# A change to a kernel

A Trainium2 kernel in raw Bass. Each change is traced through the code before it is run; then its result is given, and at the end why.

## The inputs

From the reference program:

~~~python
kernel_name = 'mk_seq_preln_d2_jaxref_r8_5d52ce'
~~~

The reference program's inputs, by name, type and shape:

~~~text
L0_attn_x: float32 [2, 512, 512]
L0_attn_wq: float32 [512, 512]
L0_attn_bq: float32 [512]
L0_attn_wk: float32 [512, 128]
L0_attn_bk: float32 [128]
L0_attn_wv: float32 [512, 128]
L0_attn_bv: float32 [128]
L0_ffn_w1: float32 [1376, 512]
L0_ffn_w2: float32 [1376, 512]
L0_ffn_w3: float32 [512, 1376]
L1_attn_W_in: float32 [2048, 512]
L1_attn_conv_w: float32 [1024, 4]
L1_attn_conv_b: float32 [1024]
L1_attn_Wx: float32 [64, 1024]
L1_attn_dt_ln_w: float32 [32]
L1_attn_b_ln_w: float32 [16]
L1_attn_c_ln_w: float32 [16]
L1_attn_Wdt: float32 [1024, 32]
L1_attn_dt_bias: float32 [1024]
L1_attn_A: float32 [1024, 16]
L1_attn_D_param: float32 [1024]
L1_attn_W_out: float32 [512, 1024]
L1_ffn_base_w: float32 [512, 512]
L1_ffn_base_b: float32 [512]
L1_ffn_A: float32 [64, 512]
L1_ffn_B: float32 [16, 512, 64]
L1_ffn_router_w: float32 [16, 512]
~~~

## The kernel

This version passes the check below. Parts that the changes do not touch are left out, as marked.

~~~python
from contextlib import ExitStack
import numpy as np
import concourse.bass as bass
from concourse import mybir
F32 = mybir.dt.float32
BF16 = mybir.dt.bfloat16
U32 = mybir.dt.uint32
ALU = mybir.AluOpType
ACT = mybir.ActivationFunctionType
AXX = mybir.AxisListType.X
P = 128
NB, S, E = 2, 512, 512
NT = NB * S // P
TS_ = S // P
EC = E // P
BANK = 512
H, KV, HD = 32, 8, 16
REP = H // KV
GC = (REP + 1) * HD
QK = KV * GC
NG = NB * KV
PARTS = 6
KROWS = PARTS * HD
HF = 1376
# ... lines 25 to 45 stand in the diff
UNITS = DC * NB * NS
NE, RR = 16, 64
LC = RR + NE
NF4 = np.array([-1.0, -0.6961928009986877, -0.5250730514526367, -0.39491748809814453, -0.28444138169288635,
# ... lines 50 to 52 left out
EDGES = (NF4[:-1] + NF4[1:]) * np.float32(0.5)
STEPS = NF4[1:] - NF4[:-1]
# ... lines 55 to 70 left out
SIGNS = sign_args()
CONSTS = {}
def constants():
    at, parts = 0, []
# ... lines 75 to 88 left out
    for part in range(3):
# ... lines 90 to 98 left out
    put("edge_bias", np.tile(np.array([c for _, c in SIGNS], np.float32), (P, 1)))
# ... lines 100 to 104 left out
def build(nc, x, cst, wqkv, bqkv, w1, w2, w3, w_in, conv, wx, lnw, wdt, acol, w_out, base_w, base_b, lora_a, lora_b, out):
    ctx = ExitStack()
    with ctx:
        sem = lambda name: ctx.enter_context(nc.semaphore(name))
        arena = ctx.enter_context(nc.sbuf_tensor("arena", [P, 53200], F32))
        psum = ctx.enter_context(nc.psum_tensor("psum", [P, 8 * BANK], F32))
        def at(off, n, rows=P):
            return arena[0:rows, off:off + n]
        def at16(off, n, rows=P):
            return arena[0:rows, off:off + n // 2].bitcast(BF16)
        def bank(b, n=1, rows=P):
            return psum[0:rows, b * BANK:(b + n) * BANK]
# ... lines 117 to 119 left out
        C = at(8192, NCST)
        const = lambda name, rows=P: C[0:rows, CONSTS[name][0]:CONSTS[name][0] + CONSTS[name][1]]
# ... lines 122 to 129 left out
        R0 = small + 144 + 1024
# ... lines 131 to 151 left out
        TMP = at(o, TS_ * REP * HD).rearrange("p (t j d) -> p t j d", t=TS_, j=REP); o += TS_ * REP * HD
        assert o <= 39460, o
        o = R0
        HT = at(o, NH * NB * S).rearrange("p (h t) -> p h t", h=NH); o += NH * NB * S
# ... lines 156 to 176 stand in the diff
        U = at(R0, DC * NB * S).rearrange("p (c t) -> p c t", c=DC)
        GS = at(R0 + 8192, DC * NB * S).rearrange("p (c t) -> p c t", c=DC)
        CR = at(R0 + 16384, NS * NB * S).rearrange("p (n t) -> p n t", n=NS)
        CV = at(49192, 2 * NB * S).rearrange("p (k t) -> p k t", k=2)
# ... lines 181 to 189 left out
        PN = at(o + 3072, NB * S, SP_)
        WB = at16(o + 4096, 3 * NB * S, SP_).rearrange("p (k t) -> p k t", k=3)
# ... lines 192 to 198 left out
        SPL = at(o + 1024, 2 * S).rearrange("p (k t) -> p k t", k=2)
# ... lines 200 to 209 left out
        BB = at(o, E); o += E
        LG = at(o, NT * LC).rearrange("p (i n) -> p i n", i=NT); o += NT * LC
        PB = at(o, NT * NE).rearrange("p (i n) -> p i n", i=NT); o += NT * NE
        OH1 = at(o, NT * NE).rearrange("p (i n) -> p i n", i=NT); o += NT * NE
        OH2 = at(o, NT * NE).rearrange("p (i n) -> p i n", i=NT); o += NT * NE
# ... lines 215 to 221 stand in the diff
        ZT = at(o, 2 * NE * RR).rearrange("p (k c n) -> p k c n", k=2, c=8); o += 2 * NE * RR
        assert o <= R0 + 32768
        ld_x = [sem("ld_x0"), sem("ld_x1")]
        ld_const, ld_qkv, ld_w3, ld_wi, ld_scan, ld_wo, ld_moe = (
            sem(n) for n in ("ld_const", "ld_qkv", "ld_w3", "ld_wi", "ld_scan", "ld_wo", "ld_moe"))
        ld_w12 = [sem("ld_w12_%d" % k) for k in range(4)]
        init_done = sem("init_done")
        ln_var, ln_rstd, ln_xn, ln_tr, ln_ev = (sem(n) for n in ("ln_var", "ln_rstd", "ln_xn", "ln_tr", "ln_ev"))
        qkv_done, rope_read, rope_done, v_done = (sem(n) for n in ("qkv_done", "rope_read", "rope_done", "v_done"))
        sk_ready, sk_tr, qt_ev = (sem(n) for n in ("sk_ready", "sk_tr", "qt_ev"))
        max_ps, max_read, ms_ready, mt_tr, mt_ev, ld_rows = (
# ... lines 233 to 240 stand in the diff
            sem(n) for n in ("u_ps", "conv_done", "u_done", "g_ps", "gs_done", "ssm_ps", "ss_ev", "sq_done",
                             "ms_ps", "rr_done", "pn_done"))
        pick_done, bs_done, c_ps, c_ev_act, c_ev_dve = (
            sem(n) for n in ("pick_done", "bs_done", "c_ps", "c_ev_act", "c_ev_dve"))
        dt_ps, sp_done, mx_done, d_done, du_done = (sem(n) for n in ("dt_ps", "sp_done", "mx_done", "d_done", "du_done"))
        b_ps, da_done, dbu_done, scan_done, g_done, ysum, y_read, y_done = (
            sem(n) for n in ("b_ps", "da_done", "dbu_done", "scan_done", "g_done", "ysum", "y_read", "y_done"))
        abs_done = sem("abs_done")
        wo_ps, x_scan = sem("wo_ps"), sem("x_scan")
        lg_ps, lg_ev, lg_sub, lg_exp, route_done, z_done, z_tr, z_ev, out_ps, out_done, st_out = (
            sem(n) for n in ("lg_ps", "lg_ev", "lg_sub", "lg_exp", "route_done", "z_done", "z_tr", "z_ev", "out_ps",
                             "out_done", "st_out"))
        bias_done = sem("bias_done")
        dve_step, act_step, pool_step = sem("dve_step"), sem("act_step"), sem("pool_step")
# ... lines 255 to 258 left out
            def step(self, ins):
                self.n += 1
                ins.then_inc(self.s, 1)
                return self.n
            def wait(self, n=None):
                self.eng.wait_ge(self.s, self.n if n is None else n)
# ... lines 265 to 280 stand in the diff
            sp.dma_start(C, cst).then_inc(ld_const, 16)
            xv = x.rearrange("(i p) e -> p i e", p=P)
            sp.dma_start(X[:, 0:TS_, :], xv[:, 0:TS_, :]).then_inc(ld_x[0], 16)
            sp.dma_start(WQ, wqkv.rearrange("(c p) n -> p c n", p=P)).then_inc(ld_qkv, 16)
            sp.dma_start(BQ, bqkv.broadcast_to([P, 768])).then_inc(ld_qkv, 16)
            sp.dma_start(X[:, TS_:NT, :], xv[:, TS_:NT, :]).then_inc(ld_x[1], 16)
            def load_w12(h):
                n = ht_rows(h)
                sp.dma_start(WR[0:n, h % RING, 0, :], w1[h * P:h * P + n, :]).then_inc(ld_w12[h % RING], 16)
                sp.dma_start(WR[0:n, h % RING, 1, :], w2[h * P:h * P + n, :]).then_inc(ld_w12[h % RING], 16)
# ... lines 291 to 295 left out
            for g in range(NG):
                sp.wait_ge(mt_ev, g + 1)
                for m in range(2):
                    for j in range(REP):
                        sp.dma_start(QT[KROWS + m:KROWS + m + 1, g % 4, j, :],
                                     MTS[REP * m + j:REP * m + j + 1, g % 2, :]).then_inc(ld_rows, 16)
            for h in range(RING, NH):
# ... lines 303 to 311 stand in the diff
            sp.dma_start(LW, lnw).then_inc(ld_scan, 16)
            sp.dma_start(WD, wdt).then_inc(ld_scan, 16)
            sp.wait_ge(y_done, UNITS // NS // 2)
            sp.dma_start(WO, w_out.rearrange("(c p) n -> p c n", p=P)).then_inc(ld_wo, 16)
            sp.wait_ge(g_done, UNITS)
            sp.dma_start(BF, lora_b.rearrange("(c p) n -> p c n", p=P)).then_inc(ld_moe, 16)
            sp.dma_start(BW, base_w.rearrange("(c p) n -> p c n", p=P)).then_inc(ld_moe, 16)
            sp.dma_start(LA, lora_a.rearrange("(c p) n -> p c n", p=P)).then_inc(ld_moe, 16)
            sp.dma_start(BB, base_b.broadcast_to([P, E])).then_inc(ld_moe, 16)
            ov = out.rearrange("(i p) e -> p i e", p=P)
            for i in range(NT):
                sp.wait_ge(out_done, i + 1)
                sp.dma_start(ov[:, i, :], X[:, i, :]).then_inc(st_out, 16)
            sp.wait_ge(st_out, 16 * NT)
        @block.vector
        def _(dve):
            own = Steps(dve, dve_step)
            def statistics(k, half):
                tiles = range(TS_ * half, TS_ * half + TS_)
                if k == 0:
# ... lines 332 to 338 stand in the diff
                    n = own.step(V.bn_stats(ST6[:, i, :], X[:, i, :]))
                for i in tiles:
                    own.wait(n - TS_ + 1 + i % TS_)
                    m = own.step(V.bn_aggr(MV[:, i, :], ST6[:, i, :]))
                own.wait(m)
                V.tensor_scalar(VARE[:, tiles[0]:tiles[0] + TS_], MV[:, tiles[0]:tiles[0] + TS_, 1], 1e-5, None,
                                ALU.add).then_inc(ln_var, 1)
            def normalise(k, tiles=range(NT)):
                for i in tiles:
# ... lines 348 to 351 left out
                    V.tensor_scalar(XN[:, i % 2, :], X[:, i, :], MV[:, i, 0:1], RSTD[:, i:i + 1],
                                    ALU.subtract, ALU.mult).then_inc(ln_xn, 1)
# ... lines 354 to 384 left out
            def w3_prepare(part):
                blocks = W3F.rearrange("p (n k) -> p n k", k=BLK)
                if part < 2:
                    half = slice(43 * part, 43 * part + 43)
# ... lines 389 to 399 left out
                else:
                    half = slice(43 * (part - 3), 43 * (part - 3) + 43)
                    own.wait()
                    V.tensor_tensor(blocks[:, half], blocks[:, half],
                                    AM3[:, 3, half].unsqueeze(2).broadcast_to([P, 43, BLK]), ALU.mult).then_inc(w3_v, 1)
            def prepare(h):
                n = ht_rows(h)
                am = AM[0:n, h % RING]
                raw = WR[0:n, h % RING].rearrange("p w e -> p (w e)").rearrange("p (b k) -> p b k", k=BLK)
                dve.wait_ge(ld_w12[h % RING], 32 * (h // RING + 1))
                if h >= RING:
                    dve.wait_ge(dq_done, 2 * (h - RING + 1))
                own.step(V.tensor_reduce(am[:, 0, :], raw, AXX, ALU.max, apply_absolute_value=True))
                own.wait()
                own.step(V.tensor_scalar(am[:, 1, :], am[:, 0, :], 0.0, None, ALU.is_equal))
                own.wait()
                own.step(V.tensor_tensor(am[:, 2, :], am[:, 0, :], am[:, 1, :], ALU.add))
                own.wait()
                V.reciprocal(am[:, 3, :], am[:, 2, :]).then_inc(am_done, 1)
            def first_tile():
                dve.wait_ge(am_done, 1)
# ... lines 421 to 427 stand in the diff
                    prepare(0)
                    first_tile()
                if i >= 3:
# ... lines 431 to 444 left out
            def finish(g):
# ... lines 446 to 453 left out
                V.tensor_tensor(TMP, o_ps[:, :, :, 0:HD],
                                REC.unsqueeze(3).broadcast_to([P, TS_, REP, HD]), ALU.mult).then_inc(et_used, 1)
                dve.wait_ge(et_used, g + 1)
                xs = X[:, TS_ * b:TS_ * b + TS_, REP * HD * kv:REP * HD * kv + REP * HD]
                V.tensor_tensor(xs, xs, TMP.rearrange("p t j d -> p t (j d)"), ALU.add).then_inc(x_attn, 1)
            for n in range(-3, NG + 2):
                for t in range(TS_):
# ... lines 461 to 467 left out
                    if n == NG - 1:
                        if t == 0:
                            statistics(1, 0)
                        else:
# ... lines 472 to 537 stand in the diff
                    w = W3G[:, g, h * P:h * P + n].rearrange("p (b k) -> p b k", k=BLK // 2)
# ... lines 539 to 576 stand in the diff
            for c in range(DC):
                dve.wait_ge(u_ps, c + 1)
                if c >= 2:
                    dve.wait_ge(u_done, c - 1)
                ps = bank(0, 2).rearrange("p (b t) -> p b t", b=NB)
# ... lines 582 to 594 left out
            V.tensor_copy(PICK, const("pick", SP_).unsqueeze(2).broadcast_to([SP_, NS, P])).then_inc(pick_done, 1)
# ... lines 596 to 600 left out
            for dst, a in ((CS, 64), (BS, RK)):
                src, hi, mid, res = (t[a:a + NS] for t in (PN, WB[:, 0], WB[:, 1], RES2))
# ... lines 603 to 681 left out
            r8 = lambda q: R8[:, q, :]
            rb = lambda a, n: a.unsqueeze(2).broadcast_to([P, NT, n])
# ... lines 684 to 686 left out
            V.tensor_tensor(PB, LG[:, :, RR:LC], rb(r8(0), NE), ALU.subtract).then_inc(lg_sub, 1)
# ... lines 688 to 701 left out
            own.step(V.tensor_tensor(r8(3), V8[:, :, 0], V8[:, :, 1], ALU.add))
            own.wait()
            own.step(V.tensor_scalar(r8(0), r8(3), 1e-6, None, ALU.add))
            own.wait()
            own.step(V.reciprocal(r8(1), r8(0)))
# ... lines 707 to 719 stand in the diff
            def low_rank(i):
                if i >= 2:
                    dve.wait_ge(z_tr, i - 1)
                V.tensor_tensor(Z[:, i % 2], PB[:, i, :].unsqueeze(2).broadcast_to([P, NE, RR]),
                                LG[:, i, 0:RR].unsqueeze(1).broadcast_to([P, NE, RR]), ALU.mult).then_inc(z_done, 1)
# ... lines 725 to 732 left out
        def _(pool):
            own = Steps(pool, pool_step)
            def rstd(k):
                for half in range(2):
                    pool.wait_ge(ln_var, 2 * k + half + 1)
                    G_.tensor_tensor(RSTD[:, TS_ * half:TS_ * half + TS_], VARE[:, TS_ * half:TS_ * half + TS_],
                                     const("mhalf"), ALU.pow).then_inc(ln_rstd, 1)
            pool.wait_ge(ld_const, 16)
# ... lines 741 to 762 stand in the diff
                sk = SK[:, g % 2]
                q, k = sk[:, :, 0:REP], sk[:, :, REP]
                if part == 0:
# ... lines 766 to 781 left out
                else:
# ... lines 783 to 787 left out
                    G_.tensor_copy(k[:, :, 2, :], LO[:, :, REP]).then_inc(sk_ready, 1)
# ... lines 789 to 798 left out
            for n in range(-3, NG + 1):
                for t in range(TS_):
                    if n + 4 < NG:
                        stack(n + 4, t)
                    sums(early(SLOT(n, t)), early(SLOT(n, t) + 1))
                if 0 <= n + 2 < NG:
# ... lines 805 to 811 stand in the diff
                if k >= 2:
                    pool.wait_ge(dbu_done, NS * (k - 1))
                G_.tensor_tensor(DU[:, k % 2, :], D[:, k % 2, :], U[:, k // NB, k % NB * S:k % NB * S + S], ALU.mult)\
                  .then_inc(du_done, 1)
            def times_gate(k):
                pool.wait_ge(y_read, k + 1)
                g = GS[:, k // NB, k % NB * S:k % NB * S + S]
                G_.tensor_tensor(g, g, YT, ALU.mult).then_inc(y_done, 1)
# ... lines 820 to 822 left out
            for m in range(UNITS):
# ... lines 824 to 831 left out
                G_.tensor_tensor(G[:, m % GN, :], HS[m % 4], CR[:, m % NS, b * S:b * S + S], ALU.mult).then_inc(g_done, 1)
# ... lines 833 to 835 left out
        def _(act):
# ... lines 837 to 849 left out
            def exps(step, q):
# ... lines 851 to 853 left out
                act.wait_ge(st_ps, n + 1)
                A.activation(PR[:, step % 3, 2 * q:2 * q + 2, :],
                             bank(2 + 2 * q, 2).rearrange("p (j t) -> p j t", j=2), ACT.Exp, scale=HD ** -0.5)\
# ... lines 857 to 890 stand in the diff
                        exps(TS_ * n + t, 0)
                    signs(early(SLOT(n, t)), early(SLOT(n, t) + 1))
                    if t == 1 and 0 <= n + 1 < NG:
# ... lines 894 to 900 left out
                    if t == 0:
                        if n >= 1:
                            act.wait_ge(pv_done, TS_ * n)
# ... lines 904 to 936 stand in the diff
                A.activation(U[:, c, :], CV[:, c % 2, :], ACT.Silu).then_inc(u_done, 1)
                act.wait_ge(g_ps, c + 1)
                A.activation(GS[:, c, :], bank(2, 2), ACT.Silu).then_inc(gs_done, 1)
            act.wait_ge(ssm_ps, 1)
            A.activation(SQ, bank(4, 2)[0:SP_], ACT.Square).then_inc(sq_done, 1)
            A.activation(SS, bank(4, 2)[0:SP_], ACT.Copy).then_inc(ss_ev, 1)
# ... lines 943 to 945 left out
            A.activation(RMS, RMS, ACT.Exp, scale=-0.5).then_inc(rr_done, 1)
            def softplus(k, part):
                buf = SPL[:, k % 2, :]
                if part == 0:
# ... lines 950 to 952 left out
                    A.activation(buf, bank(6 + k % 2), ACT.Abs, bias=CP[:, k // NB, 5:6]).then_inc(abs_done, 1)
# ... lines 954 to 992 left out
        def _(pe):
# ... lines 994 to 1014 left out
            used = {"mt": 0, "qt": 0, "et": 0}
# ... lines 1016 to 1019 left out
            def turn_stack(g, r):
# ... lines 1021 to 1023 left out
                dst = bank(7)[0:KROWS].bitcast(BF16)
# ... lines 1025 to 1052 left out
            def values(step):
                g, t = step // TS_, step % TS_
                pe.wait_ge(exp_done, 2 * step + 2)
                if t == 0 and g:
                    pe.wait_ge(os_ev, g)
                for j in range(REP):
                    mm = T.matmul(bank(6)[32 * j:32 * j + 32], V1[:, TS_ * (g // KV) + t, g % KV, :],
                                  PR[:, step % 3, j, :], start=(t == 0), stop=(t == TS_ - 1))
                mm.then_inc(pv_done, 1)
# ... lines 1062 to 1087 left out
            pe.wait_ge(os_ev, NG)
            transpose_ln(1)
            def turn_w12(h):
                n = ht_rows(h)
                for w in range(2):
# ... lines 1093 to 1099 stand in the diff
            def turn_w3(p):
                n = ht_rows(p)
                pe.wait_ge(w3_dq, p + 1)
                if p >= 2:
                    pe.wait_ge(w3_ev, p - 1)
                for j in range(2):
                    for r in range(2):
                        mm = T.transpose(bank(p % 2)[0:n, (2 * j + r) * P:(2 * j + r) * P + P],
                                         W3R[:, j, r, p * P:p * P + n], ident)
                mm.then_inc(w3_tr, 1)
            def out_part(rng, i):
                k, (lo, hi) = NT * rng + i, Y_RANGES[rng]
                pe.wait_ge(ht_done, 2 * hi)
                pe.wait_ge(w3_ev, hi)
                if k == 0:
                    pe.wait_ge(ln_ev, 2 * NT)
                if k >= 2:
                    pe.wait_ge(x_ffn, k - 1)
                for h in range(lo, hi):
                    n = ht_rows(h)
                    mm = T.matmul(bank(6 + k % 2), HT[0:n, h, i * P:i * P + P], DQ3[0:n, h, :],
                                  start=(h == lo), stop=(h == hi - 1))
                mm.then_inc(y_ps, 1)
            for h in range(NH):
                n = ht_rows(h)
                turn_w12(h)
                pe.wait_ge(dq_ev, 2 * (h + 1))
                if h == 0:
                    pe.wait_ge(ln_ev, 2 * NT)
                for b in range(NB):
                    if h:
                        pe.wait_ge(ht_done, 2 * (h - 1) + b + 1)
                    for w in range(2):
                        for c in range(EC):
# ... lines 1134 to 1149 stand in the diff
            def to_ssm(c):
                pe.wait_ge(u_done, c + 1)
                for b in range(NB):
                    mm = T.matmul(bank(4 + b)[0:SP_], WX[:, c, :], U[:, c, b * S:b * S + S], start=(c == 0), stop=(c == DC - 1))
                if c == DC - 1:
                    mm.then_inc(ssm_ps, 1)
            for c in range(DC):
                for half in range(2):
                    if c:
                        pe.wait_ge((conv_done, gs_done)[half], c)
# ... lines 1160 to 1163 left out
                    mm.then_inc((u_ps, g_ps)[half], 1)
# ... lines 1165 to 1289 left out
~~~

## The check

Each version is built for the chip and then run in the instruction-level simulator with its race detector on. The run must end, and the outputs must be finite and agree with the reference within bounds. A version can fail by a data race, a semaphore race, a deadlock, NaN or inf, wrong values, a read of memory that it has not written, or a refusal by the build. The simulator fills memory that was never written with NaN and refuses most reads of bytes that still belong to an earlier tile. The race detector takes semaphore waits and drains, with what follows from them, as order. Queue order serves between TensorE's matmuls and transposes, except in the row-tile case below; on another engine it does not order a compute instruction's write after an earlier compute instruction's read, whatever the distance. It also counts as data races, when nothing orders them, two engines on one PSUM bank and 32-partition quadrant, reads included; two matmuls from different row tiles of one tiling mode into one bank and quadrant; and two Pool instructions in which different Q7 cores both read or both write the same 16 partitions, the cores being counted from each operand's start partition. A wait on an engine's compute instruction covers its earlier compute instructions. Most reads of SBUF or PSUM bytes last written under another tensor's name are refused, padding included.

## Change 1, to the kernel above

~~~diff
--- before.py
+++ after.py
@@ -25,21 +25,20 @@
 NH = -(-HF // P)
 BLK = 64
 EDGES_N = 15
-W1, W2, W3 = range(3)
-SIGN_TILES = (2, 4, 6, 8, 10)
-PIECES = [(W1, 0), (W2, 0), (W3, 0), (W3, 1), (W3, 2), (W3, 3), (W2, 2), (W3, 4), (W2, 4), (W3, 5), (W2, 6), (W3, 6),
-          (W3, 7), (W2, 8), (W3, 8), (W2, 10), (W3, 9), (W3, 10)]
-SIGN_STEPS = EDGES_N * len(PIECES)
-EARLY_MAX = 82
-by_vector = lambda h: 0 if h == 0 else 1 if h in SIGN_TILES else 2
-W3_AFTER = {0: (0, 1), 1: (2, 3), 3: (4,), 4: (5,), 6: (6,), 8: (7,), 9: (8,), 10: (9, 10)}
-STEPS_BY = [80, 98, 114, 141, 154, 180, 193, 221, 234, 257, 270]
-for h_, by in enumerate(STEPS_BY):
-    assert h_ not in SIGN_TILES or by >= EDGES_N * (PIECES.index((W2, h_)) + 1)
-    assert all(by + 13 >= EDGES_N * (PIECES.index((W3, p)) + 1) for p in W3_AFTER.get(h_, ()))
-Y_RANGES = ((0, 4), (4, 8), (8, NH))
-Y_AFTER = {4: [(0, i) for i in range(0, 4)], 6: [(0, i) for i in range(4, 8)], 8: [(1, i) for i in range(0, 4)]}
-Y_LAST = [(1, i) for i in range(4, 8)]
+W12, W3 = range(2)
+PAIRS = [tuple(range(p, min(p + 2, NH))) for p in range(0, NH, 2)]
+EARLY = [(W12, 0), (W3, 0), (W3, 1)]
+LATE = [(W12, h) for h in range(1, NH)] + [(W3, k) for k in range(2, len(PAIRS))]
+EARLY_STEPS = EDGES_N * len(EARLY)
+LATE_STEPS = EDGES_N * len(LATE)
+LATE_END = {unit: EDGES_N * (k + 1) for k, unit in enumerate(LATE)}
+LATE_END[(W12, 0)] = 0
+W3_EARLY_AFTER = {0: (0, 1), 1: (2, 3)}
+Y_RANGES = ((0, 4), (4, 8), (8, 10), (10, NH))
+NR = len(Y_RANGES)
+Y_AFTER = {4: [(0, i) for i in range(0, 2)], 5: [(0, i) for i in range(2, 4)], 6: [(0, i) for i in range(4, 6)],
+           7: [(0, i) for i in range(6, 8)]}
+Y_W3 = {3: 1, 4: 2, 5: 3}
 DI, NS, RK, KC = 1024, 16, 32, 4
 DC = DI // P
 SP_ = 80
@@ -156,21 +155,22 @@
         DQ3 = at(o, NH * E).rearrange("p (h e) -> p h e", h=NH); o += NH * E
         DQT = at(o, 2 * 2 * E).rearrange("p (k w c h) -> p k w c h", k=2, w=2, c=EC); o += 2 * 2 * E
         SG = at(o, NB * S); o += NB * S
-        NTB = at(o, 2 * 2 * E).rearrange("p (k n) -> p k n", k=2); o += 4 * E
-        NACC = at(o, 2 * E); o += 2 * E
+        NMARK = 4
+        MARK = at(o, NMARK * 2 * E).rearrange("p (k n) -> p k n", k=NMARK); o += NMARK * 2 * E
+        NACC = at(o, 2 * 2 * E).rearrange("p (k n) -> p k n", k=2); o += 4 * E
         DQ = at(o, 2 * 2 * E).rearrange("p (k w e) -> p k w e", k=2, w=2); o += 4 * E
         assert o <= 39460, o
         AM3 = at(39460, 4 * 86).rearrange("p (q n) -> p q n", q=4)
         AMX = at(39804, 172).rearrange("p (g b) -> p g b", g=4)
-        W3A = at(39976, 2 * BANK).rearrange("p (k n) -> p k n", k=2)
+        EACC = [at(39976, 2 * BANK), at(R0 + 11008, 2 * BANK)]
+        EMARK = at(R0, 4 * BANK).rearrange("p (k n) -> p k n", k=2)
         W3F = at(41000, 4 * HF)
         W3R = at(41000, 4 * HF).rearrange("p (j r h) -> p j r h", j=2, r=2)
         W3G = at(41000, 4 * HF).rearrange("p (g h) -> p g h", g=4)
         RING = 4
         WR = at(46504, RING * 2 * E).rearrange("p (k w e) -> p k w e", k=RING, w=2)
         o = 46504 + RING * 2 * E
-        W3M = at(o, 2 * BANK).rearrange("p (k n) -> p k n", k=2); o += 2 * BANK
-        W3T = at(o, 2 * BANK).rearrange("p (k n) -> p k n", k=2); o += 2 * BANK
+        ETERM = at(o, 4 * BANK).rearrange("p (k n) -> p k n", k=2); o += 4 * BANK
         AM = at(o, RING * 4 * 16).rearrange("p (k q n) -> p k q n", k=RING, q=4); o += RING * 64
         assert o <= 53200, o
         WI = at(41000, EC * 2 * DI).rearrange("p (c n) -> p c n", c=EC)
@@ -215,7 +215,7 @@
         V8 = at(o, NT * 8).rearrange("p (i n) -> p i n", i=NT); o += NT * 8
         I8 = at(o, NT * 8).bitcast(U32).rearrange("p (i n) -> p i n", i=NT); o += NT * 8
         IF = at(o, NT * 2).rearrange("p (i n) -> p i n", i=NT); o += NT * 2
-        W12 = at(o, NT * 2).rearrange("p (i n) -> p i n", i=NT); o += NT * 2
+        ROUTE_W = at(o, NT * 2).rearrange("p (i n) -> p i n", i=NT); o += NT * 2
         R8 = at(o, 4 * NT).rearrange("p (q i) -> p q i", q=4); o += 4 * NT
         Z = at(o, 2 * NE * RR).rearrange("p (k e r) -> p k e r", k=2, e=NE)
         ZF = at(o, 2 * NE * RR).rearrange("p (k c n) -> p k c n", k=2, c=8); o += 2 * NE * RR
@@ -233,8 +233,9 @@
             sem(n) for n in ("max_ps", "max_read", "ms_ready", "mt_tr", "mt_ev", "ld_rows"))
         st_ps, exp_done, pv_done, os_ev, et_tr, et_used, x_attn = (
             sem(n) for n in ("st_ps", "exp_done", "pv_done", "os_ev", "et_tr", "et_used", "x_attn"))
-        am_done, w2_v, w3_v, w3_t, w3_add, w3_dq, w3_tr, w3_ev = (
-            sem(n) for n in ("am_done", "w2_v", "w3_v", "w3_t", "w3_add", "w3_dq", "w3_tr", "w3_ev"))
+        am_done, w3_v, e_term, e_add, w3_dq, w3_tr, w3_ev, mark_done = (
+            sem(n) for n in ("am_done", "w3_v", "e_term", "e_add", "w3_dq", "w3_tr", "w3_ev", "mark_done"))
+        mark_used = [sem("mark_used_lo"), sem("mark_used_hi")]
         nf_v, dq_done, dq_tr, dq_ev, gu_ps, silu_done, ht_done, y_ps, x_ffn = (
             sem(n) for n in ("nf_v", "dq_done", "dq_tr", "dq_ev", "gu_ps", "silu_done", "ht_done", "y_ps", "x_ffn"))
         u_ps, conv_done, u_done, g_ps, gs_done, ssm_ps, ss_ev, sq_done, ms_ps, rr_done, pn_done = (
@@ -265,16 +266,24 @@
         block = ctx.enter_context(nc.Block())
         V, A, G_, T = nc.vector, nc.scalar, nc.gpsimd, nc.tensor
         ht_rows = lambda h: min(P, HF - h * P)
-        early = lambda slot: min(slot * 9 // 10 + max(0, slot - 60) * 2 // 10, EARLY_MAX)
+        SLOT = lambda n, t: TS_ * (n + 3) + t
+        early = lambda slot: min(max(0, slot) * EARLY_STEPS // SLOT(NG - 1, 0), EARLY_STEPS)
         adds_after = lambda s: (EDGES_N - 1) * (s // EDGES_N) + s % EDGES_N
-        SLOT = lambda n, t: TS_ * (n + 3) + t
-        def piece(q):
-            m, h = PIECES[q]
-            return W3G[:, :, h * P:h * P + ht_rows(h)] if m == W3 else WR[0:ht_rows(h), h % RING, m, :]
-        def like(buf, q):
-            m, h = PIECES[q]
-            n = ht_rows(h)
-            return buf[:, 0:4 * n].rearrange("p (g h) -> p g h", g=4) if m == W3 else buf[0:n]
+        def codes(unit):
+            m, k = unit
+            if m == W12:
+                return WR[0:ht_rows(k), k % RING]
+            lo = PAIRS[k][0] * P
+            return W3G[:, :, lo:lo + sum(ht_rows(p) for p in PAIRS[k])]
+        def like(buf, unit):
+            m, k = unit
+            if m == W12:
+                return buf[0:ht_rows(k)].rearrange("p (w e) -> p w e", w=2)
+            n = sum(ht_rows(p) for p in PAIRS[k])
+            return buf[:, 0:4 * n].rearrange("p (g h) -> p g h", g=4)
+        def half_of(a, w):
+            n = a.shape[1] // 2
+            return a[:, n * w:n * w + n]
         STEP_SUM = float(np.float32(float(NF4[0]) + float(STEPS.astype(np.float64).sum()) / 2))
         @block.sync
         def _(sp):
@@ -303,9 +312,8 @@
                 sp.wait_ge(dq_done, 2 * (h - RING + 1))
                 load_w12(h)
             sp.wait_ge(dq_done, 2 * NH)
-            sp.wait_ge(w3_add, (EDGES_N - 1) * len(PIECES))
+            sp.wait_ge(w3_tr, NH)
             sp.dma_start(CP, conv.rearrange("(c p) n -> p c n", p=P)).then_inc(ld_scan, 16)
-            sp.wait_ge(w3_tr, NH)
             sp.dma_start(WI, w_in.rearrange("(c p) n -> p c n", p=P)).then_inc(ld_wi, 16)
             sp.dma_start(WX, wx.rearrange("(c p) n -> p c n", p=P)).then_inc(ld_scan, 16)
             sp.dma_start(AC, acol).then_inc(ld_scan, 16)
@@ -332,7 +340,7 @@
                     dve.wait_ge(ld_x[half], 16)
                 else:
                     dve.wait_ge((None, x_attn, x_ffn, x_scan)[k],
-                                (None, KV * (half + 1), 2 * NT + TS_ * (half + 1), TS_ * (half + 1))[k])
+                                (None, KV * (half + 1), (NR - 1) * NT + TS_ * (half + 1), TS_ * (half + 1))[k])
                 if k:
                     dve.wait_ge(ln_xn, NT * k)
                 for i in tiles:
@@ -421,7 +429,7 @@
                 for w in range(2):
                     v = WR[:, 0, w, :].rearrange("p (b k) -> p b k", k=BLK)
                     V.tensor_tensor(v, v, AM[:, 0, 3, w * (E // BLK):(w + 1) * (E // BLK)].unsqueeze(2)
-                                    .broadcast_to([P, E // BLK, BLK]), ALU.mult).then_inc(w2_v, 1)
+                                    .broadcast_to([P, E // BLK, BLK]), ALU.mult).then_inc(nf_v, 1)
             for i in range(NT):
                 rope(i)
                 if i == 1:
@@ -472,66 +480,44 @@
                             prepare(t)
             dve.wait_ge(et_tr, NG)
             dve.wait_ge(pv_done, NG * TS_)
-            def nf4(h):
+            def scaled(h):
                 n = ht_rows(h)
-                ws = by_vector(h)
-                am, wide = AM[0:n, h % RING], ws * E
-                v = WR[0:n, h % RING].rearrange("p w e -> p (w e)")[:, 0:wide]
-                acc = NACC[0:n, 0:wide]
-                b3 = lambda a: a.rearrange("p (b k) -> p b k", k=BLK)
-                rb = lambda a: a.unsqueeze(2).broadcast_to([n, wide // BLK, BLK])
+                b3 = WR[0:n, h % RING].rearrange("p w (b k) -> p (w b) k", k=BLK)
                 dve.wait_ge(am_done, h + 1)
-                if ws == 0:
-                    scale_codes(h)
-                    return
-                V.tensor_tensor(b3(v), b3(v), rb(am[:, 3, 0:wide // BLK]), ALU.mult).then_inc(nf_v, 1)
-                dve.wait_ge(nf_v, h)
-                dve.wait_ge(dq_done, 2 * h)
-                def edge(i):
-                    return own.step(V.tensor_scalar(NTB[0:n, i % 2, 0:wide], v, float(EDGES[i]), float(STEPS[i]),
-                                                    ALU.is_gt, ALU.mult))
-                edge(0)
-                last = edge(1)
-                own.wait(last)
-                added = own.step(V.scalar_tensor_tensor(acc, NTB[0:n, 0, 0:wide], float(NF4[0]), NTB[0:n, 1, 0:wide],
-                                                        ALU.add, ALU.add))
-                own.wait(added)
-                made = edge(2)
-                for i in range(3, EDGES_N + 1):
-                    before = added
-                    if i < EDGES_N:
-                        nxt = edge(i)
-                    own.wait(max(made, before))
-                    added = own.step(V.tensor_tensor(acc, acc, NTB[0:n, (i - 1) % 2, 0:wide], ALU.add))
-                    if i < EDGES_N:
-                        made = nxt
-                        own.wait(added)
-                    if i in (10, 12, 14):
-                        out_add(h - 1, i // 2 - 5)
-                    if i == 6 and h + 3 < NH:
-                        prepare(h + 3)
-                    if i == 12 and ws == 2:
-                        hidden(h - 1, 0)
-                        hidden(h - 1, 1)
-                own.wait(added)
-                scale_codes(h)
-            def scale_codes(h):
-                n, ws, am = ht_rows(h), by_vector(h), AM[0:ht_rows(h), h % RING]
-                b3 = lambda a: a.rearrange("p (b k) -> p b k", k=BLK)
+                V.tensor_tensor(b3, b3, AM[0:n, h % RING, 3].unsqueeze(2).broadcast_to([n, 2 * E // BLK, BLK]), ALU.mult)\
+                 .then_inc(nf_v, 1)
+            def edge(t):
+                u, i = divmod(t, EDGES_N)
+                unit = LATE[u]
+                mark, acc = like(MARK[:, t % NMARK], unit), like(NACC[:, u % 2], unit)
+                dve.wait_ge(mark_done, t + 1)
+                step = float(STEPS[i]) / 2
+                if i == 0 and u >= 2:
+                    if LATE[u - 2][0] == W12:
+                        dve.wait_ge(dq_done, 2 * (LATE[u - 2][1] + 1))
+                    else:
+                        dve.wait_ge(w3_dq, sum(len(PAIRS[k]) for k in range(LATE[u - 2][1] + 1)))
+                for w, used in enumerate(mark_used):
+                    part = half_of(acc, w)
+                    if i == 0:
+                        V.tensor_scalar(part, half_of(mark, w), step, STEP_SUM, ALU.mult, ALU.add).then_inc(used, 1)
+                    else:
+                        dve.wait_ge(used, t)
+                        V.scalar_tensor_tensor(part, half_of(mark, w), step, part, ALU.mult, ALU.add).then_inc(used, 1)
+            def scale_codes(h, acc, fused):
+                n, am = ht_rows(h), AM[0:ht_rows(h), h % RING]
                 for w in range(2):
                     if h >= 2:
                         dve.wait_ge(dq_tr, 2 * (h - 2) + w + 1)
                     dst = DQ[0:n, h % 2, w].rearrange("p (b k) -> p b k", k=BLK)
+                    src = acc[:, w].rearrange("p (b k) -> p b k", k=BLK)
                     scale = am[:, 0, w * (E // BLK):(w + 1) * (E // BLK)].unsqueeze(2).broadcast_to([n, E // BLK, BLK])
-                    if w < ws:
-                        V.tensor_tensor(dst, b3(NACC[0:n, w * E:w * E + E]), scale, ALU.mult).then_inc(dq_done, 1)
+                    if fused:
+                        V.scalar_tensor_tensor(dst, src, STEP_SUM, scale, ALU.add, ALU.mult).then_inc(dq_done, 1)
                     else:
-                        dve.wait_ge(w3_add, (EDGES_N - 1) * (PIECES.index((w, h)) + 1))
-                        V.scalar_tensor_tensor(dst, b3(WR[0:n, h % RING, w, :]), STEP_SUM, scale, ALU.add, ALU.mult)\
-                         .then_inc(dq_done, 1)
-            def w3_finish(h):
+                        V.tensor_tensor(dst, src, scale, ALU.mult).then_inc(dq_done, 1)
+            def w3_finish_early(h):
                 n = ht_rows(h)
-                dve.wait_ge(w3_add, (EDGES_N - 1) * (PIECES.index((W3, h)) + 1))
                 per = P // (BLK // 2)
                 nb = n // (BLK // 2)
                 for g in range(4):
@@ -539,38 +525,64 @@
                     ins = V.scalar_tensor_tensor(w, w, STEP_SUM, AMX[:, g, per * h:per * h + nb].unsqueeze(2)
                                                  .broadcast_to([P, nb, BLK // 2]), ALU.add, ALU.mult)
                 ins.then_inc(w3_dq, 1)
+            def w3_finish(k, acc):
+                per, at_ = P // (BLK // 2), 0
+                for p in PAIRS[k]:
+                    n = ht_rows(p)
+                    nb = n // (BLK // 2)
+                    src = acc[:, :, at_:at_ + n].rearrange("p g (b k) -> p g b k", k=BLK // 2)
+                    dst = W3G[:, :, p * P:p * P + n].rearrange("p g (b k) -> p g b k", k=BLK // 2)
+                    scale = AMX[:, :, per * p:per * p + nb].unsqueeze(3).broadcast_to([P, 4, nb, BLK // 2])
+                    V.tensor_tensor(dst, src, scale, ALU.mult).then_inc(w3_dq, 1)
+                    at_ += n
             def hidden(h, b):
                 n, t = ht_rows(h), slice(b * S, b * S + S)
                 dve.wait_ge(silu_done, 2 * h + b + 1)
                 V.tensor_tensor(HT[0:n, h, t], SG[0:n, t], bank(4 + b)[0:n], ALU.mult).then_inc(ht_done, 1)
-            def out_add(h, k):
-                if k < len(Y_AFTER.get(h, ())):
-                    out_tile(*Y_AFTER[h][k])
             def out_tile(rng, i):
                 n = NT * rng + i
                 dve.wait_ge(y_ps, n + 1)
                 if rng:
                     dve.wait_ge(x_ffn, n - NT + 1)
                 V.tensor_tensor(X[:, i, :], X[:, i, :], bank(6 + n % 2), ALU.add).then_inc(x_ffn, 1)
+            scaled(1)
             statistics(1, 1)
-            nf4(0)
+            dve.wait_ge(e_add, EDGES_N - 1)
+            scale_codes(0, codes((W12, 0)), True)
             normalise(1)
-            for p in W3_AFTER[0]:
-                w3_finish(p)
-            for h in range(1, NH):
-                nf4(h)
-                out_add(h - 1, 3)
-                if by_vector(h) < 2:
-                    hidden(h - 1, 0)
-                    hidden(h - 1, 1)
-                for p in W3_AFTER.get(h, ()):
-                    w3_finish(p)
-            hidden(NH - 1, 0)
-            hidden(NH - 1, 1)
-            for rng, i in Y_LAST + [(2, i) for i in range(NT)]:
-                out_tile(rng, i)
-                if (rng, i) == (2, TS_ - 1):
-                    statistics(2, 0)
+            dve.wait_ge(e_add, (EDGES_N - 1) * len(EARLY))
+            for p in range(4):
+                w3_finish_early(p)
+            for t in range(LATE_STEPS):
+                edge(t)
+                u, i = divmod(t, EDGES_N)
+                m, k = LATE[u]
+                if m == W12 and i == 4 and k + 1 < NH:
+                    scaled(k + 1)
+                if m == W12 and i == 7 and k + 3 < NH:
+                    prepare(k + 3)
+                for h in range(NH):
+                    for b in range(NB):
+                        if t + 1 == LATE_END[W12, h] + (10, 17)[b]:
+                            hidden(h, b)
+                    for j, (rng, tile) in enumerate(Y_AFTER.get(h, ())):
+                        if t + 1 == LATE_END[W12, h] + 20 + 3 * j:
+                            out_tile(rng, tile)
+                for j in range(NT):
+                    if t + 1 == LATE_END[W3, 3] + 5 + 3 * j:
+                        out_tile(1, j)
+                if i == EDGES_N - 1:
+                    for used in mark_used:
+                        dve.wait_ge(used, t + 1)
+                    if m == W12:
+                        scale_codes(k, like(NACC[:, u % 2], LATE[u]), False)
+                    else:
+                        w3_finish(k, like(NACC[:, u % 2], LATE[u]))
+            for rng in range(2, NR):
+                for i in range(NT):
+                    out_tile(rng, i)
+                    if (rng, i) == (NR - 1, TS_ - 1):
+                        statistics(2, 0)
             statistics(2, 1)
             normalise(2)
             dve.wait_ge(ld_scan, 16 * 5)
@@ -707,13 +719,13 @@
             own.wait()
             own.step(V.tensor_scalar(r8(2), r8(1), 0.5, None, ALU.mult))
             own.wait()
-            own.step(V.tensor_tensor(W12, V8[:, :, 0:2], rb(r8(2), 2), ALU.mult))
+            own.step(V.tensor_tensor(ROUTE_W, V8[:, :, 0:2], rb(r8(2), 2), ALU.mult))
             iota = const("iota").unsqueeze(1).broadcast_to([P, NT, NE])
             for k, oh in enumerate((OH1, OH2)):
                 own.wait()
                 own.step(V.tensor_tensor(oh, iota, rb(IF[:, :, k], NE), ALU.is_equal))
                 own.wait()
-                own.step(V.tensor_tensor(oh, oh, rb(W12[:, :, k], NE), ALU.mult))
+                own.step(V.tensor_tensor(oh, oh, rb(ROUTE_W[:, :, k], NE), ALU.mult))
             own.wait()
             own.step(V.tensor_tensor(PB, OH1, OH2, ALU.add))
             own.wait()
@@ -741,22 +753,15 @@
             rstd(0)
             def sums(lo, hi):
                 for s in range(lo, hi):
-                    q, i = divmod(s, EDGES_N)
+                    u, i = divmod(s, EDGES_N)
                     if i:
                         k = adds_after(s)
-                        pool.wait_ge(w3_t, s + 1)
+                        pool.wait_ge(e_term, s + 1)
                         if k > 1:
-                            pool.wait_ge(w3_add, k - 1)
-                        acc = like(W3A[:, q % 2], q)
-                        dst = piece(q) if i == EDGES_N - 1 else acc
-                        G_.tensor_tensor(dst, acc, like(W3T[:, s % 2], q), ALU.add).then_inc(w3_add, 1)
-                    if i == EDGES_N // 2 + 1 and q + 1 < len(PIECES) and PIECES[q + 1][0] != W3 and q > 0:
-                        h = PIECES[q + 1][1]
-                        n = ht_rows(h)
-                        pool.wait_ge(am_done, h + 1)
-                        w = piece(q + 1).rearrange("p (b k) -> p b k", k=BLK)
-                        G_.tensor_tensor(w, w, AM[0:n, h % RING, 3, E // BLK:2 * E // BLK].unsqueeze(2)
-                                         .broadcast_to([n, E // BLK, BLK]), ALU.mult).then_inc(w2_v, 1)
+                            pool.wait_ge(e_add, k - 1)
+                        acc = like(EACC[u % 2], EARLY[u])
+                        dst = codes(EARLY[u]) if i == EDGES_N - 1 else acc
+                        G_.tensor_tensor(dst, acc, like(ETERM[:, s % 2], EARLY[u]), ALU.add).then_inc(e_add, 1)
             def stack(g, part):
                 b, kv = g // KV, g % KV
                 r = R[:, TS_ * b:TS_ * b + TS_, GC * kv:GC * kv + GC].rearrange("p t (s d) -> p t s d", d=HD)
@@ -805,7 +810,7 @@
                     split_max(n + 2)
             s0 = early(SLOT(NG, TS_))
             rstd(1)
-            sums(s0, SIGN_STEPS)
+            sums(s0, EARLY_STEPS)
             rstd(2)
             def times_u(k):
                 pool.wait_ge(d_done, k + 1)
@@ -857,34 +862,46 @@
                  .then_inc(exp_done, 1)
             made = {}
             def sign(s):
-                q, i = divmod(s, EDGES_N)
-                if i == 0 and PIECES[q][0] == W3:
+                u, i = divmod(s, EDGES_N)
+                unit = EARLY[u]
+                if s == 0:
+                    act.wait_ge(nf_v, 2)
+                if i == 0 and unit[0] == W3:
                     act.wait_ge(w3_v, 2)
-                if i == 0 and PIECES[q][0] != W3:
-                    act.wait_ge(w2_v, sum(m != W3 for m, _ in PIECES[:q + 1]))
                 if s >= 2:
-                    act.wait_ge(w3_t, s - 1)
-                rows = P if PIECES[q][0] == W3 else ht_rows(PIECES[q][1])
-                made[s] = own.step(A.activation(like(W3M[:, s % 2], q), piece(q), ACT.Sign, scale=float(SIGNS[i][0]),
-                                                bias=const("edge_bias", rows)[:, i:i + 1]))
+                    act.wait_ge(e_term, s - 1)
+                src = codes(unit)
+                made[s] = own.step(A.activation(like(EMARK[:, s % 2], unit), src, ACT.Sign, scale=float(SIGNS[i][0]),
+                                                bias=const("edge_bias", src.shape[0])[:, i:i + 1]))
             def signs(lo, hi):
                 for s in range(lo, hi):
-                    q, i = divmod(s, EDGES_N)
+                    u, i = divmod(s, EDGES_N)
                     if s == 0:
                         sign(0)
-                    if s + 1 < SIGN_STEPS:
+                    if s + 1 < EARLY_STEPS:
                         sign(s + 1)
                     own.wait(made[s])
                     if i == 0:
-                        dst = W3A[:, q % 2]
-                        if q >= 2:
-                            act.wait_ge(w3_add, (EDGES_N - 1) * (q - 1))
+                        dst = EACC[u % 2]
+                        if u >= 2:
+                            act.wait_ge(e_add, (EDGES_N - 1) * (u - 1))
                     else:
-                        dst = W3T[:, s % 2]
+                        dst = ETERM[:, s % 2]
                         if s >= 3:
-                            act.wait_ge(w3_add, adds_after(s - 2))
-                    A.activation(like(dst, q), like(W3M[:, s % 2], q), ACT.Copy, scale=float(STEPS[i]) / 2)\
-                     .then_inc(w3_t, 1)
+                            act.wait_ge(e_add, adds_after(s - 2))
+                    A.activation(like(dst, EARLY[u]), like(EMARK[:, s % 2], EARLY[u]), ACT.Copy,
+                                 scale=float(STEPS[i]) / 2).then_inc(e_term, 1)
+            def mark(t):
+                u, i = divmod(t, EDGES_N)
+                unit = LATE[u]
+                if i == 0 and unit[0] == W12:
+                    act.wait_ge(nf_v, unit[1] + 2)
+                if t >= NMARK:
+                    for used in mark_used:
+                        act.wait_ge(used, t - NMARK + 1)
+                src = codes(unit)
+                A.activation(like(MARK[:, t % NMARK], unit), src, ACT.Sign, scale=float(SIGNS[i][0]),
+                             bias=const("edge_bias", src.shape[0])[:, i:i + 1]).then_inc(mark_done, 1)
             for n in range(-3, NG + 1):
                 for t in range(TS_):
                     if 0 <= n < NG:
@@ -904,33 +921,46 @@
                             if n >= 3:
                                 act.wait_ge(et_tr, n - 2)
                             A.activation(OS[:, (n - 1) % 2, :], bank(6), ACT.Copy).then_inc(os_ev, 1)
-            s = early(SLOT(NG, TS_))
-            signs(s, s + 1)
-            s += 1
+            signs(early(SLOT(NG, TS_)), EARLY_STEPS)
+            for t in range(NMARK - 1):
+                mark(t)
             evac_ln(1)
-            for h in range(NH):
+            def evac_w12(h):
                 n = ht_rows(h)
-                signs(s, STEPS_BY[h])
-                s = STEPS_BY[h]
                 for w in range(2):
                     act.wait_ge(dq_tr, 2 * h + w + 1)
                     if h >= 2:
                         act.wait_ge(gu_ps, 2 * (h - 1))
                     A.activation(DQT[:, h % 2, w, :, 0:n], bank(w).rearrange("p (c h) -> p c h", c=EC)[:, :, 0:n], ACT.Copy)\
                      .then_inc(dq_ev, 1)
-                for b in range(2):
-                    to = min(STEPS_BY[h] + (8, 13)[b], SIGN_STEPS) if h < NH - 1 else SIGN_STEPS
-                    signs(s, to)
-                    s = to
-                    act.wait_ge(gu_ps, 2 * h + b + 1)
-                    if h:
-                        act.wait_ge(ht_done, 2 * (h - 1) + b + 1)
-                    A.activation(SG[0:n, b * S:b * S + S], bank(2 + b)[0:n], ACT.Silu).then_inc(silu_done, 1)
-                for p in W3_AFTER.get(h, ()):
-                    m = ht_rows(p)
-                    act.wait_ge(w3_tr, p + 1)
-                    A.activation(DQ3[0:m, p, :].rearrange("p (j q r) -> p j r q", j=2, r=2),
-                                 bank(p % 2)[0:m].rearrange("p (j r q) -> p j r q", j=2, r=2), ACT.Copy).then_inc(w3_ev, 1)
+            def silu(h, b):
+                n = ht_rows(h)
+                act.wait_ge(gu_ps, 2 * h + b + 1)
+                if h:
+                    act.wait_ge(ht_done, 2 * (h - 1) + b + 1)
+                A.activation(SG[0:n, b * S:b * S + S], bank(2 + b)[0:n], ACT.Silu).then_inc(silu_done, 1)
+            def evac_w3(p):
+                m = ht_rows(p)
+                act.wait_ge(w3_tr, p + 1)
+                A.activation(DQ3[0:m, p, :].rearrange("p (j q r) -> p j r q", j=2, r=2),
+                             bank(p % 2)[0:m].rearrange("p (j r q) -> p j r q", j=2, r=2), ACT.Copy).then_inc(w3_ev, 1)
+            for t in range(NMARK - 1, LATE_STEPS + NMARK):
+                if t < LATE_STEPS:
+                    mark(t)
+                for h in range(NH):
+                    end = LATE_END[W12, h]
+                    if t == end + 3:
+                        evac_w12(h)
+                    for b in range(NB):
+                        if t == end + (11, 18)[b]:
+                            silu(h, b)
+                    if t == end + 20:
+                        for p in W3_EARLY_AFTER.get(h, ()):
+                            evac_w3(p)
+                for k in range(2, len(PAIRS)):
+                    if t == LATE_END[W3, k] + 3:
+                        for p in PAIRS[k]:
+                            evac_w3(p)
             evac_ln(2)
             for c in range(DC):
                 act.wait_ge(conv_done, c + 1)
@@ -1093,7 +1123,7 @@
                     pe.wait_ge(dq_done, 2 * h + w + 1)
                     if h and w == 0:
                         pe.wait_ge(dq_ev, 2 * h)
-                        pe.wait_ge(w3_ev, max(1, sum(len(W3_AFTER.get(k, ())) for k in range(h))))
+                        pe.wait_ge(w3_ev, 2 * min(h, 2))
                     for c in range(EC):
                         mm = T.transpose(bank(w)[:, c * P:c * P + n], DQ[0:n, h % 2, w, c * P:c * P + P], ident[0:n, 0:n])
                     mm.then_inc(dq_tr, 1)
@@ -1134,16 +1164,20 @@
                             mm = T.matmul(bank(2 + 2 * w + b)[0:n], DQT[:, h % 2, w, c, 0:n], XNT[:, c, b * S:b * S + S],
                                           start=(c == 0), stop=(c == EC - 1))
                     mm.then_inc(gu_ps, 1)
-                for p in W3_AFTER.get(h, ()):
+                for p in W3_EARLY_AFTER.get(h, ()):
                     if p < 2:
                         pe.wait_ge(dq_ev, 2 * (h + 1))
                     turn_w3(p)
                 for rng, i in Y_AFTER.get(h, ()):
                     out_part(rng, i)
-            for rng, i in Y_LAST + [(2, i) for i in range(NT)]:
-                out_part(rng, i)
+            for k in range(2, len(PAIRS)):
+                for p in PAIRS[k]:
+                    turn_w3(p)
+                if k in Y_W3:
+                    for i in range(NT):
+                        out_part(Y_W3[k], i)
             transpose_ln(2)
-            pe.wait_ge(x_ffn, 3 * NT)
+            pe.wait_ge(x_ffn, NR * NT)
             pe.wait_ge(ld_wi, 16)
             pe.wait_ge(ld_scan, 16 * 5)
             pe.wait_ge(ln_ev, 3 * NT)
~~~

### Trace

1. The diff, hunk by hunk.
- Units: `EARLY` holds 3 units (45 steps). `LATE` holds (W12,1..10) and (W3,2..5), 14 units and 210 steps. New tables are `LATE_END`, `W3_EARLY_AFTER`, `Y_RANGES` with four ranges, `Y_W3`.
- Memory: `MARK` (4 slots) and two-slot `NACC` replace `NTB`; `EACC`, `EMARK` at R0 and `ETERM` replace `W3A/W3M/W3T`.
- `W12` the tile becomes `ROUTE_W`.
- Semaphores: `e_term`, `e_add`, `mark_done`, `mark_used[2]` are added; `w2_v`, `w3_t`, `w3_add` go.
- Helpers `early`, `codes`, `like`, `half_of`.
- SP: the `CP` load now follows `w3_tr`.
- DVE: `first_tile` increments `nf_v`; `scaled`, `edge`, `scale_codes`, `w3_finish` and a t loop replace `nf4`.
- Pool: `sums` covers only early units.
- ACT: `sign/signs` for early units, `mark` for late ones, evacuations placed by t.
- PE: the `w3_ev` wait in `turn_w12`, W3 turns and output parts move.

2. Space. From R0: HT 11264, DQ3 5632, DQT 2048, SG 1024, MARK 4096, NACC 2048, DQ 2048, so 28160 words against the former 25088. `assert o <= 39460` needs R0 ≤ 11300. R0 depends on `small`, in lines left out, so the total cannot be formed. ETERM takes 2048 words, as W3M and W3T did together, so that end is unchanged.

3. Early units. `early(2) = 2*45//72 = 1`, so ACT runs s = 0 at slot 1; by slot 72 all 45 are issued. `sign(s)` waits `e_term >= s-1`, meaning copy s-2 has read its EMARK slot. Copy s = 3 waits `adds_after(1) = 1`, the add that read ETERM slot 1. For u = 2, `act.wait_ge(e_add, 14)` frees EACC[0]. The last add of a unit writes `codes`, and `e_term` covers its Sign reads. These counts close.

4. Does EMARK at R0 overwrite a live attention buffer? `sign(0)` waits `nf_v >= 2`, from `first_tile`, which runs while `rope(1)` is current. What lies at R0 then is in lines 131 to 151, left out, as are ACT's first lines. This stays open and carries no verdict.

5. Does MARK overwrite attention data? `mark(0)` is for (W12,1) and waits `nf_v >= 3`. `first_tile` gives 2 and `scaled(1)` the third, after `dve.wait_ge(et_tr, NG)` and `dve.wait_ge(pv_done, NG * TS_)`. DVE's earlier work is covered by the same increment, so this closes for the users those waits cover.

6. Edges. `edge(t)` waits `mark_done >= t+1`; for i > 0 it waits `used >= t`, so each half-accumulation sees its predecessor. `mark(t)` waits both `used >= t-3`, so edge t-4 has read slot t % 4. At t = 30 (u = 2) DVE waits `dq_done >= 2*(1+1) = 4`, from `scale_codes(1)` after t = 14. For the last W3 unit, k = 5, u-2 is k = 3: `w3_dq >= 8`, that is 4 early plus 2 plus 2. Pair 5 holds one tile of 96 rows: nb = 3, AMX columns 40..42 of 43. These close.

7. Ring. `prepare(k+3)` at i = 7 of unit k waits `dq_done >= 2k`; unit k-1 has already brought it to 2k. SP reloads on the same count. It closes.

8. The evacuation schedule on ACT against PE's order is a question of progress. `LATE_END[(W12,0)] = 0`. (W12,1) is index 0 of `LATE`, so `LATE_END[(W12,1)] = 15*(0+1) = 15`. ACT's trips:
- t = 3: `evac_w12(0)`, since end + 3 = 3.
- t = 11: `silu(0,0)`; t = 18: `silu(0,1)`.
- t = 18: `evac_w12(1)`, since 15 + 3 = 18.
- t = 20: `for p in W3_EARLY_AFTER.get(0, ()): evac_w3(p)`, p = 0 and 1.

So ACT reaches `evac_w12(1)` two trips before `evac_w3(0)`.

9. Can `evac_w12(1)` be satisfied at t = 18? It opens with `act.wait_ge(dq_tr, 2 * h + w + 1)`, that is `dq_tr >= 3`. PE raises `dq_tr` once per w in `turn_w12`: h = 0 gives 2, and the third comes from `turn_w12(1)`, w = 0. Before that transpose PE executes `pe.wait_ge(w3_ev, 2 * min(h, 2))`, that is `w3_ev >= 2`.

10. Who raises `w3_ev`? The printed increment is in `evac_w3`, on ACT. The diff removed the former inline one. The two for p = 0 and 1 stand at t = 20; pairs 2 and up come only at `LATE_END[W3, k] + 3`, beyond 150. At t = 18 `w3_ev` is 0. ACT waits for `dq_tr` 3, PE waits for `w3_ev` 2, and ACT cannot pass t = 18 to provide it.

11. Could the loop order within t = 18 help? For h = 0 only `t == end + 18` holds, giving `silu(0,1)`; the test `t == end + 20` is false. Then h = 1 gives `evac_w12(1)`. The Trainium skill states ScalarE's queue is strict FIFO, so the later `evac_w3` cannot overtake a blocked wait. PE's one permitted reorder pulls a weight load ahead; it does not carry a later transpose past this wait in any way that raises `dq_tr`.

12. Is the state reached at all? Up to t = 18 marks need edges through 14, which DVE supplies without needing ACT beyond t = 14. `hidden(0,0)` at t+1 = 10 is after edge 9 and needs `silu(0,0)` at ACT t = 11. ACT's `mark(11)` needs only edge 7. `hidden(0,1)` follows edge 16 and needs `silu(0,1)` at t = 18; `mark(18)` needs edge 14. These meet, so the run arrives at the cycle of step 10.

13. DVE then stops as well: `mark(19)` is never issued, so `edge(19)` waits for `mark_done >= 20`. Every schedule ends this way. Removing `CP`'s `w3_add` wait and renaming `ROUTE_W` add nothing sooner. The possible overlap of step 4 rests on unprinted lines and ranks below. The forecast is a hang with ACT on `dq_tr` and PE on `w3_ev`.

Verdict before the run: it deadlocks (chance of passing: 3 in 100).

### Result

The version deadlocked.

~~~text
DeadlockException: Deadlock detected!
simulate(): machine quiescent with 26 timeline(s) still parked — deadlock:
  core 0 I-11064: parked on SemWait { wait: SyncWait { sync_type: semaphore, id: 145, ant_name: Some("w3_ev"), wait_mode: sem_ge_imm, wait_value: Some(2), wait_reg: None }, receive_overhead_ns: 29 }
  core 0 I-1372: parked on SemWait { wait: SyncWait { sync_type: semaphore, id: 146, ant_name: Some("mark_done"), wait_mode: sem_ge_imm, wait_value: Some(20), wait_reg: None }, receive_overhead_ns: 11 }
  core 0 I-217: parked on SemWait { wait: SyncWait { sync_type: semaphore, id: 150, ant_name: Some("dq_done"), wait_mode: sem_ge_imm, wait_value: Some(6), wait_reg: None }, receive_overhead_ns: 0 }
  core 0 I-5406: parked on SemWait { wait: SyncWait { sync_type: semaphore, id: 114, ant_name: Some("ln_var"), wait_mode: sem_ge_imm, wait_value: Some(5), wait_reg: None }, receive_overhead_ns: 35 }
[cut]
~~~

## Trying a fix

Steps 8 to 10 found it: PE parks on `w3_ev` 2, DVE on `mark_done` 20. The pair must be evacuated before the next `evac_w12`, likewise at trip 33. A similar cycle waits at trip 198: `evac_w3(8)` blocks `mark(199)`, which `out_tile(1, 5)` needs; PE wants its `x_ffn` 14 first.

~~~diff
--- before.py
+++ after.py
@@ -570,5 +570,5 @@
                             out_tile(rng, tile)
                 for j in range(NT):
-                    if t + 1 == LATE_END[W3, 3] + 5 + 3 * j:
+                    if t + 1 == LATE_END[W3, 3] + 5 + 2 * j:
                         out_tile(1, j)
                 if i == EDGES_N - 1:
@@ -955,5 +955,5 @@
                         if t == end + (11, 18)[b]:
                             silu(h, b)
-                    if t == end + 20:
+                    if t == end + 18:
                         for p in W3_EARLY_AFTER.get(h, ()):
                             evac_w3(p)
~~~

At trips 18 and 33 the smaller h comes first, so `silu` and both `evac_w3` calls precede the next `evac_w12`. `out_tile(1, 5)` moves from edge 199 to edge 194, which needs only `mark(194)`, and tile 7 to edge 198, inside 210. Pair 5 keeps trip 213, the loop's last. The counts through range 3 close. The main risk is an overlap with left-out attention buffers at R0, or a race that the hang hid. Chance of passing: 77 in 100.

The patched version passed the check.

The run confirms that the two edits together pass the check; the patched version was not run on a chip. No run tested either edit alone, so the cycle at trip 198 rests on the recount. The patch cures the fault: no wait is dropped, the four evacuations of W3 tiles 0 to 3 come two trips earlier and the range 1 tiles follow at closer spacing. By the same count, moving the pair 4 evacuation one trip later would mend the second place too, since `mark(199)` comes first in trip 199; this was not run.

## Why change 1 failed

The rule is that a call on an in-order queue may not wait on another engine for something that only a later call of the same queue starts. It comes from the code's waits, with the Trainium skill's strict FIFO for ScalarE. Before the change ACT ran its W3 evacuations for h inside pass h, ahead of the next pass's W12 evacuation, and PE used the same order.

The second place obeys the same rule across three engines: `mark` calls feed DVE's edges, and DVE's output tiles free PE to turn the next W3 pair. An evacuation of that pair must not stand ahead of a mark which those tiles need.

A chip would hang too, since unsatisfiable semaphore waits hang there; not run.

The trace in hindsight. Steps 8 to 10 decided it, and they hold. Step 13's forecast of `edge(19)` waiting matches the message. The trace stopped at the first cycle and did not reach the late one, between the pair 4 evacuation and the range 1 output tiles.

Steps 2 and 4 rested on left-out lines. Step 2's space doubt is settled, because the version was built and simulated. Step 4's question about `EMARK` at R0 was not answered by the first run. The patched version leaves that placement as it was and passed the check, which says nothing of a chip.

To carry over. When work on an in-order queue is placed by trip-number offsets, sort the calls of neighbouring units by trip and check that no call waits on another engine that needs a later call of the same queue. Go on through the last units after the first cycle is found.
